# A change to a kernel

A Trainium2 kernel in raw Bass. Each change is traced through the code before it is run; then its result is given, and at the end why.

## The inputs

From the reference program:

~~~python
kernel_name = 'mk_adj_preln_d2_adj_r2_35f4e7'
~~~

The reference program's inputs, by name, type and shape:

~~~text
x: float32 [16, 512, 128]
adj: int32 [16, 512, 512]
L0_gnn_w_rel1: float32 [2, 128, 128]
L0_gnn_w_root1: float32 [128, 128]
L0_gnn_b1: float32 [128]
L0_gnn_w_rel2: float32 [2, 128, 128]
L0_gnn_w_root2: float32 [128, 128]
L0_gnn_b2: float32 [128]
L1_gnn_a_0: float32 [128, 1]
L1_gnn_a_1: float32 [128, 1]
L1_gnn_a_2: float32 [128, 1]
L1_gnn_a_3: float32 [128, 1]
~~~

## The kernel

This version passes the check below. Parts that the changes do not touch are left out, as marked.

~~~python
from contextlib import ExitStack
import concourse.bass as bass
from concourse import mybir
P = 128
BATCHES, NODES, DIM = 16, 512, 128
TILES = NODES // P
RELATION = 1
LN_EPS = 1e-5
SLOPE = 0.2
NEG_INF = -9e15
AWAY = -NEG_INF / SLOPE
KINDS = 4
UNROLL = 4
WEIGHTS = 5 + KINDS
VCOLS = DIM + 2
F32 = mybir.dt.float32
F32R = mybir.dt.float32r
BF16 = mybir.dt.bfloat16
I32 = mybir.dt.int32
ALU = mybir.AluOpType
ACT = mybir.ActivationFunctionType
def build(nc, x, adj, w_rel1, w_root1, b1, w_rel2, w_root2, b2, a_k, out):
# ... lines 23 to 25 left out
    with ExitStack() as ctx:
        def sb(name, shape, dt=F32):
            return ctx.enter_context(nc.sbuf_tensor(name, [P] + shape, dt))
        def ring(name, n, shape, dt=F32):
            return [sb(f"{name}{i}", shape, dt) for i in range(n)]
        def bank(name):
            return ctx.enter_context(nc.psum_tensor(name, [P, 512], F32))
        def sem(name):
            return ctx.enter_context(nc.semaphore(name))
        ident = sb("ident", [P])
        away_ident = sb("away_ident", [P], BF16)
        ones_bf = sb("ones_bf", [2], BF16)
# ... lines 38 to 41 left out
        a_cols = sb("a_cols", [KINDS])
# ... lines 43 to 50 left out
        unmask = ring("unmask", UNROLL, [TILES, NODES], BF16)
# ... lines 52 to 62 left out
        hT = sb("hT", [NODES])
        agg1T = sb("agg1T", [NODES])
        e1T = sb("e1T", [NODES])
        a1T = sb("a1T", [NODES])
# ... lines 67 to 69 left out
        agg2T = sb("agg2T", [NODES])
        e2 = sb("e2", [TILES, DIM])
        x_minus_1 = ring("x_minus_1", 2, [TILES, DIM])
        q2 = sb("q2", [TILES, DIM])
        x2 = ring("x2", UNROLL, [TILES, DIM])
        stats2 = ring("stats2", 2, [TILES, 6])
        mean_var2 = ring("mean_var2", 2, [TILES, 2])
        neg_mean2 = ring("neg_mean2", 2, [TILES])
        var_eps2 = ring("var_eps2", 2, [TILES])
        rstd2 = ring("rstd2", 2, [TILES])
        z2 = ring("z2", 2, [TILES, DIM])
        h3 = ring("h3", 2, [TILES, VCOLS])
        h3T = ring("h3T", 2, [NODES])
        g3T = ring("g3T", 2, [NODES])
        t4 = ring("t4", 2, [NODES])
        score = ring("score", 2, [NODES])
        row_max = ring("row_max", 2, [TILES])
        shifted = ring("shifted", 2, [NODES])
        probT = ring("probT", 2, [TILES, P])
        inv_sum = ring("inv_sum", 2, [TILES])
        y_out = ring("y_out", 2, [TILES, DIM])
        above_1 = sb("above_1", [TILES, NODES], BF16)
        above_sums = sb("above_sums", [BATCHES])
# ... lines 93 to 96 left out
        gnn_a, gnn_c, gnn_b = bank("gnn_a"), bank("gnn_c"), bank("gnn_b")
        score_ps = [bank("score_ps0"), bank("score_ps1")]
        probT_ps = [bank("probT_ps0"), bank("probT_ps1")]
        value_ps = bank("value_ps")
        kind_ps = [score_ps[0], score_ps[1], gnn_a, gnn_c]
# ... lines 102 to 105 left out
        s_ident0, s_ident, s_away, s_const = sem("s_ident0"), sem("s_ident"), sem("s_away"), sem("s_const")
        s_b2, s_b2hi, s_b2parts = sem("s_b2"), sem("s_b2hi"), sem("s_b2parts")
        s_mask, s_unmask = sem("s_mask"), sem("s_unmask")
        s_stats1, s_mv1, s_lnin1 = sem("s_stats1"), sem("s_mv1"), sem("s_lnin1")
        s_rstd1, s_z1, s_hhi, s_hlo = sem("s_rstd1"), sem("s_z1"), sem("s_hhi"), sem("s_hlo")
        s_deg, s_degmax, s_invdeg = sem("s_deg"), sem("s_degmax"), sem("s_invdeg")
        s_bc, s_invbc = sem("s_bc"), sem("s_invbc")
        s_zT, s_hT, s_agg1, s_agg1T = sem("s_zT"), sem("s_hT"), sem("s_agg1"), sem("s_agg1T")
        s_v1, s_e1, s_a1, s_y1T = sem("s_v1"), sem("s_e1"), sem("s_a1"), sem("s_y1T")
        s_y1, s_y1hi, s_y1lo = sem("s_y1"), sem("s_y1hi"), sem("s_y1lo")
        s_agg2, s_agg2T, s_v2, s_e2 = sem("s_agg2"), sem("s_agg2T"), sem("s_v2"), sem("s_e2")
        s_xm1, s_q2, s_x2 = sem("s_xm1"), sem("s_q2"), sem("s_x2")
        s_stats2, s_mv2, s_lnin2 = sem("s_stats2"), sem("s_mv2"), sem("s_lnin2")
        s_rstd2, s_z2, s_h3, s_z2T = sem("s_rstd2"), sem("s_z2"), sem("s_h3"), sem("s_z2T")
        s_h3T, s_g3T = sem("s_h3T"), sem("s_g3T")
        s_score, s_t4, s_max, s_shift = sem("s_score"), sem("s_t4"), sem("s_max"), sem("s_shift")
        s_shiftT, s_prob, s_value = sem("s_shiftT"), sem("s_prob"), sem("s_value")
        s_invsum, s_y = sem("s_invsum"), sem("s_y")
        s_above = sem("s_above")
        s_kept = [sem(f"s_kept{i}") for i in range(UNROLL)]
        s_asum, s_atotal, s_kinds = sem("s_asum"), sem("s_atotal"), sem("s_kinds")
        r_in, r_unmask, r_out = sem("r_in"), sem("r_unmask"), sem("r_out")
        r_stats, r_mv, r_lnin, r_rstd = sem("r_stats"), sem("r_mv"), sem("r_lnin"), sem("r_rstd")
        r_z, r_h3, r_zT, r_h3T, r_g = sem("r_z"), sem("r_h3"), sem("r_zT"), sem("r_h3T"), sem("r_g")
# ... lines 130 to 132 left out
        def nth(b, k=1, per=1):
            loop, off = b
            return loop * (UNROLL * per) + (off * per + k)
        def arrivals(b, slots):
            loop, off = b
            return loop * (UNROLL // slots * 16) + 16 * (off // slots + 1)
        def wait_alone(eng, s_held, *waits):
            waits = [(s_done, v if isinstance(v, int) else eng.to_reg(v)) for s_done, v in waits]
            eng.wait_ge(s_held, 1)
            for s_done, v in waits:
                eng.wait_ge(s_done, v)
        def ago(b, n):
            return (b[0], b[1] - n)
        def has(b, n):
            return not isinstance(b[0], int) or b[1] >= n
        def steps(eng, step):
            for s in range(-1, 3):
                step(s, 0)
            with eng.Fori(0, 3) as loop:
                for u in range(3, 3 + UNROLL):
                    step(u, loop)
            for s in range(15, BATCHES + 2):
                step(s, 0)
        def stages(s, loop):
            found = [(loop, s + 1), (loop, s), (loop, s - 1), (loop, s - 2)]
            if isinstance(loop, int):
                found = [b if 0 <= b[1] < BATCHES else None for b in found]
            return found
        def second_pass(eng, batch):
            eng.wait_ge(s_kinds, 1)
            found = eng.value_load(other_kinds[0:1, 0:1], min_val=0, max_val=1)
            with eng.If_ne(eng.to_reg(found), 0):
                with eng.Fori(0, BATCHES) as i:
                    batch(i)
        def count(i, k=1, per=1):
            return i * per + k
        block = ctx.enter_context(nc.Block())
        @block.sync
        def _(sp):
            def load(b, first=False):
                loop, off = b
                row = loop * UNROLL + off
                if has(b, UNROLL):
                    sp.wait_ge(s_xm1, nth(ago(b, UNROLL)))
                sp.dma_start(x_in[off % UNROLL][:], x_tiles[bass.ds(row, 1), :, :, :].rearrange("b p t d -> (b p) t d")
                             ).then_inc(s_x[off % UNROLL], 16)
                if has(b, 2):
                    sp.wait_ge(s_mask, nth(ago(b, 2)))
                    sp.wait_ge(s_above, nth(ago(b, 2)))
                sp.dma_start(adj_in[off % 2][:], adj_tiles[bass.ds(row, 1), :, :, :].rearrange("b p t n -> (b p) t n")
                             ).then_inc(s_adj[off % 2], 16)
            def store(b):
                loop, off = b
                sp.wait_ge(s_x2, nth(b))
                sp.dma_start(x2_kept[:, bass.ds(loop * UNROLL + off, 1), :, :].rearrange("p b t d -> p (b t) d"),
                             x2[off % UNROLL][:]).then_inc(s_kept[off % UNROLL], 16)
                sp.wait_ge(s_y, nth(b, TILES, TILES))
                sp.dma_start(out_tiles[bass.ds(loop * UNROLL + off, 1), :, :, :].rearrange("b p t d -> (b p) t d"),
                             y_out[off % 2][:]).then_inc(s_out[off % 2], 16)
# ... lines 192 to 201 left out
            def step(s, loop):
                ahead, _, _, att = [(loop, s + 2), None, None, (loop, s - 2)]
                if not isinstance(loop, int) or ahead[1] < BATCHES:
                    load(ahead)
                if not isinstance(loop, int) or att[1] >= 0:
                    store(att)
# ... lines 208 to 215 left out
            for i in range(2):
                sp.wait_ge(s_out[i], 16 * BATCHES // 2)
            for i in range(UNROLL):
                sp.wait_ge(s_kept[i], 16 * BATCHES // UNROLL)
            def batch(i):
                sp.dma_start(adj_in[0][:], adj_tiles[bass.ds(i, 1), :, :, :].rearrange("b p t n -> (b p) t n")
                             ).then_inc(r_in, 16)
                sp.dma_start(x2[0][:], x2_kept[:, bass.ds(i, 1), :, :].rearrange("p b t d -> p (b t) d")
                             ).then_inc(r_in, 16)
                sp.wait_ge(r_y, count(i, TILES, TILES))
                sp.dma_start(out_tiles[bass.ds(i, 1), :, :, :].rearrange("b p t d -> (b p) t d"),
                             y_out[0][:]).then_inc(r_out, 16)
                wait_alone(sp, s_kinds, (r_out, count(i, 16, 16)))
            second_pass(sp, batch)
        @block.gpsimd
        def _(pool):
            nc.gpsimd.memset(ident[:], 0.0).then_inc(s_ident0, 1)
            nc.gpsimd.memset(minus_half[:], -0.5)
            pool.wait_ge(s_ident0, 1)
            nc.gpsimd.affine_select(out=ident[:], in_=ident[:], compare_op=ALU.not_equal, fill=1.0, base=0,
                                    pattern=[[-1, P]], channel_multiplier=1).then_inc(s_ident, 1)
            def step(s, loop):
                load, gnn1, gnn2, att = stages(s, loop)
                if gnn2:
                    nc.gpsimd.tensor_scalar(x_minus_1[gnn2[1] % 2][:], x_in[gnn2[1] % UNROLL][:], 1.0, -1.0,
                                            ALU.mult, ALU.add).then_inc(s_xm1, 1)
                if load:
                    slot, slot2 = load[1] % UNROLL, load[1] % 2
                    pool.wait_ge(s_x[slot], arrivals(load, UNROLL))
                    pool.wait_ge(s_lnin1, nth(load))
                    nc.gpsimd.tensor_tensor(rstd1[slot2][:], var_eps1[slot2][:], minus_half[:],
                                            ALU.pow).then_inc(s_rstd1, 1)
                    z1_free = []
                    if has(load, 2):
                        z1_free = [(s_hlo, nth(ago(load, 2))), (s_zT, nth(ago(load, 2)))]
                    wait_alone(pool, s_ident, (s_rstd1, nth(load)), *z1_free)
                    for t in range(TILES):
                        last = nc.gpsimd.tensor_scalar(z1[slot2][:, t, :], x_in[slot][:, t, :],
# ... lines 254 to 257 left out
                    if has(load, UNROLL):
                        unmask_free = [(s_score, nth(ago(load, UNROLL), TILES, TILES))]
                    wait_alone(pool, s_ident, (s_mask, nth(load)), *unmask_free)
                    nc.gpsimd.tensor_scalar(unmask[slot][:], mask[slot][:].bitcast(F32), 1.0, -1.0,
                                            ALU.mult, ALU.add).then_inc(s_unmask, 1)
                if gnn2:
                    slot2 = gnn2[1] % 2
                    pool.wait_ge(s_lnin2, nth(gnn2))
                    nc.gpsimd.tensor_tensor(rstd2[slot2][:], var_eps2[slot2][:], minus_half[:],
                                            ALU.pow).then_inc(s_rstd2, 1)
                    wait_alone(pool, s_ident, (s_rstd2, nth(gnn2)), (s_x2, nth(gnn2)))
                    for t in range(TILES):
                        last = nc.gpsimd.tensor_scalar(z2[slot2][:, t, :], x2[gnn2[1] % UNROLL][:, t, :],
                                                       neg_mean2[slot2][:, t:t + 1], rstd2[slot2][:, t:t + 1],
                                                       ALU.add, ALU.mult)
                    last.then_inc(s_z2, 1)
            steps(pool, step)
            def batch(i):
                pool.wait_ge(r_lnin, count(i))
                nc.gpsimd.tensor_tensor(rstd2[0][:], var_eps2[0][:], minus_half[:], ALU.pow).then_inc(r_rstd, 1)
                wait_alone(pool, s_ident, (r_rstd, count(i)))
                for t in range(TILES):
                    last = nc.gpsimd.tensor_scalar(z2[0][:, t, :], x2[0][:, t, :], neg_mean2[0][:, t:t + 1],
                                                   rstd2[0][:, t:t + 1], ALU.add, ALU.mult)
                last.then_inc(r_z, 1)
            second_pass(pool, batch)
        @block.scalar
        def _(act):
            act.wait_ge(s_const, 1)
            def step(s, loop):
                load, gnn1, gnn2, att = stages(s, loop)
                if isinstance(loop, int) and s == 0:
                    act.wait_ge(s_weights, WEIGHTS * 16)
                def t4_of(t):
                    act.wait_ge(s_score, nth(att, t + 1, TILES))
                    if t >= 2 or has(att, 1):
                        act.wait_ge(s_max, nth(att, t + 1 - 2, TILES))
                    nc.scalar.activation(t4[t % 2][:], score_ps[t % 2][:], ACT.Relu,
                                         scale=(1 - SLOPE) / SLOPE).then_inc(s_t4, 1)
                def exp_of(t):
                    act.wait_ge(s_shiftT, nth(att, t + 1, TILES))
                    if t >= 2 or has(att, 1):
                        act.wait_ge(s_value, nth(att, t + 1 - 2, TILES))
                    nc.scalar.activation(probT[t % 2][:], probT_ps[t % 2][:], ACT.Exp).then_inc(s_prob, 1)
                if gnn2:
                    act.wait_ge(s_y1, nth(gnn2))
                    if has(gnn2, 1):
                        act.wait_ge(s_agg2, nth(ago(gnn2, 1)))
                    nc.scalar.activation(y1_hi[:], gnn_b[:], ACT.Copy).then_inc(s_y1hi, 1)
                if att:
                    t4_of(0)
                    t4_of(1)
                    exp_of(0)
                if gnn1:
                    act.wait_ge(s_bc, nth(gnn1))
                    if has(gnn1, 2):
                        act.wait_ge(s_agg2T, nth(ago(gnn1, 2)))
                    nc.scalar.activation(inv_deg_bc[gnn1[1] % 2][:], gnn_a[:], ACT.Copy).then_inc(s_invbc, 1)
                if gnn1:
                    act.wait_ge(s_zT, nth(gnn1))
                    if has(gnn1, 1):
                        act.wait_ge(s_v1, nth(ago(gnn1, 1)))
                    nc.scalar.activation(hT[:], gnn_c[:], ACT.Relu).then_inc(s_hT, 1)
                if gnn2:
                    act.wait_ge(s_v2, nth(gnn2))
                    if has(gnn2, 1):
                        act.wait_ge(s_q2, nth(ago(gnn2, 1)))
                    nc.scalar.activation(e2[:], gnn_b[:], ACT.Exp).then_inc(s_e2, 1)
                if att:
                    exp_of(1)
                    t4_of(2)
                if load:
                    row, off = load[0] * UNROLL + load[1], load[1]
                    act.wait_ge(s_adj[off % 2], arrivals(load, 2))
                    if has(load, 1):
                        act.wait_ge(s_above, nth(ago(load, 1)))
                    nc.scalar.activation(above_1[:], adj_in[off % 2][:], ACT.Relu, bias=minus_one[:, 0:1],
                                         accum_out=above_sums[:, bass.ds(row, 1)]
# ... lines 336 to 339 left out
                if gnn1:
                    act.wait_ge(s_v1, nth(gnn1))
                    if has(gnn1, 1):
                        act.wait_ge(s_a1, nth(ago(gnn1, 1)))
                    nc.scalar.activation(e1T[:], gnn_c[:], ACT.Exp, bias=b1_col[:, 0:1]).then_inc(s_e1, 1)
                if att:
                    exp_of(3)
                if gnn2:
                    slot2 = gnn2[1] % 2
                    act.wait_ge(s_z2T, nth(gnn2))
                    if has(gnn2, 2):
                        act.wait_ge(s_score, nth(ago(gnn2, 2), TILES, TILES))
                    nc.scalar.activation(h3T[slot2][:], gnn_b[:], ACT.Relu).then_inc(s_h3T, 1)
                    act.wait_ge(s_h3T, nth(gnn2))
                    nc.scalar.activation(g3T[slot2][:], h3T[slot2][:], ACT.Copy,
                                         scale=a_cols[:, 0:1]).then_inc(s_g3T, 1)
            steps(act, step)
            g_k = [g3T[0], g3T[1], agg1T, agg2T]
            def batch(i):
                act.wait_ge(r_zT, count(i))
                nc.scalar.activation(h3T[0][:], gnn_b[:], ACT.Relu).then_inc(r_h3T, 1)
                act.wait_ge(r_h3T, count(i))
                for k in range(KINDS):
                    nc.scalar.activation(g_k[k][:], h3T[0][:], ACT.Copy, scale=a_cols[:, k:k + 1]).then_inc(r_g, 1)
                for t in range(TILES):
                    act.wait_ge(r_most, count(i, (t + 1) * KINDS, TILES * KINDS))
                    nc.scalar.activation(t4[0][:], score[0][:], ACT.Relu,
                                         scale=(1 - SLOPE) / SLOPE).then_inc(r_t4, 1)
                    act.wait_ge(r_shiftT, count(i, t + 1, TILES))
                    nc.scalar.activation(probT[0][:], probT_ps[0][:], ACT.Exp).then_inc(r_prob, 1)
            second_pass(act, batch)
        @block.vector
        def _(dve):
# ... lines 373 to 377 left out
            nc.vector.memset(h3[1][:], 1.0)
            dve.wait_ge(s_ident, 1)
            nc.vector.tensor_scalar(away_ident[:], ident[:], AWAY, None, ALU.mult)
            nc.vector.tensor_scalar(ones_r[:], ident[:], 0.0, 1.0, ALU.mult, ALU.add).then_inc(s_away, 1)
            def moments(src, stats, mean_var, neg_mean, var_eps, s_stats, s_mv, s_lnin, done):
                for t in range(TILES):
                    last = nc.vector.bn_stats(stats[:, t, :], src[:, t, :])
                last.then_inc(s_stats, 1)
                wait_alone(dve, s_const, (s_stats, done))
                for t in range(TILES):
                    last = nc.vector.bn_aggr(mean_var[:, t, :], stats[:, t, :])
                last.then_inc(s_mv, 1)
                dve.wait_ge(s_mv, done)
                nc.vector.tensor_scalar(neg_mean[:], mean_var[:, :, 0], -1.0, None, ALU.mult)
                nc.vector.tensor_scalar(var_eps[:], mean_var[:, :, 1], LN_EPS, None, ALU.add).then_inc(s_lnin, 1)
            def split_b2():
                dve.wait_ge(s_b2, 32)
                dve.wait_ge(s_const, 1)
                nc.vector.tensor_scalar(b2_hi[:], b2_rows[:], 1.0, None, ALU.mult)
                nc.vector.tensor_scalar(b2_parts[:], b2_rows[:], 1.0, None, ALU.mult).then_inc(s_b2hi, 1)
                dve.wait_ge(s_b2hi, 1)
                nc.vector.tensor_tensor(b2_parts[32:64, :], b2_rows[32:64, :], b2_hi[32:64, :].bitcast(F32),
                                        ALU.subtract).then_inc(s_b2parts, 1)
            def step(s, loop):
                load, gnn1, gnn2, att = stages(s, loop)
# ... lines 403 to 405 left out
                def max_of(t):
                    wait_alone(dve, s_const, (s_t4, nth(att, t + 1, TILES)))
                    nc.vector.tensor_tensor_reduce(
                        out=score[t % 2][:], in0=score_ps[t % 2][:], in1=t4[t % 2][:], scale=SLOPE,
                        scalar=-3e38, op0=ALU.add, op1=ALU.max,
                        accum_out=row_max[att[1] % 2][:, t:t + 1]).then_inc(s_max, 1)
                    dve.wait_ge(s_max, nth(att, t + 1, TILES))
                    if t >= 2 or has(att, 1):
                        dve.wait_ge(s_shiftT, nth(att, t + 1 - 2, TILES))
                    nc.vector.tensor_scalar(shifted[t % 2][:], score[t % 2][:], row_max[att[1] % 2][:, t:t + 1],
                                            None, ALU.subtract).then_inc(s_shift, 1)
                def out_of(t):
                    slot2 = att[1] % 2
                    if t == 0 and has(att, 2):
                        dve.wait_ge(s_out[slot2], arrivals(ago(att, 2), 2))
                    dve.wait_ge(s_value, nth(att, t + 1, TILES))
                    nc.vector.reciprocal(inv_sum[slot2][:, t:t + 1], value_ps[:, DIM:DIM + 1]).then_inc(s_invsum, 1)
                    dve.wait_ge(s_invsum, nth(att, t + 1, TILES))
                    nc.vector.scalar_tensor_tensor(out=y_out[slot2][:, t, :], in0=value_ps[:, 0:DIM],
                                                   scalar=inv_sum[slot2][:, t:t + 1],
                                                   in1=x2[att[1] % UNROLL][:, t, :],
                                                   op0=ALU.mult, op1=ALU.add).then_inc(s_y, 1)
                if gnn2:
                    dve.wait_ge(s_y1hi, nth(gnn2))
# ... lines 430 to 444 left out
                if gnn2:
                    dve.wait_ge(s_agg2, nth(gnn2))
                    dve.wait_ge(s_invbc, nth(gnn2))
                    nc.vector.tensor_tensor(agg2T[:], gnn_b[:], inv_deg_bc[gnn2[1] % 2][:],
                                            ALU.mult).then_inc(s_agg2T, 1)
                if load:
                    slot, slot2 = load[1] % UNROLL, load[1] % 2
                    dve.wait_ge(s_x[slot], arrivals(load, UNROLL))
                    if has(load, 2):
                        dve.wait_ge(s_z1, nth(ago(load, 2)))
                    moments(x_in[slot], stats1[slot2], mean_var1[slot2], neg_mean1[slot2], var_eps1[slot2],
                            s_stats1, s_mv1, s_lnin1, nth(load))
                if load:
                    slot, slot2 = load[1] % UNROLL, load[1] % 2
                    dve.wait_ge(s_adj[slot2], arrivals(load, 2))
                    if has(load, UNROLL):
                        dve.wait_ge(s_agg2, nth(ago(load, UNROLL)))
                        dve.wait_ge(s_unmask, nth(ago(load, UNROLL)))
                    nc.vector.tensor_scalar(mask[slot][:], adj_in[slot2][:], 1.0, None,
                                            ALU.is_equal).then_inc(s_mask, 1)
                if gnn2:
# ... lines 466 to 471 left out
                    if has(gnn2, UNROLL):
                        dve.wait_ge(s_kept[gnn2[1] % UNROLL], arrivals(ago(gnn2, UNROLL), UNROLL))
                    nc.vector.scalar_tensor_tensor(out=x2[gnn2[1] % UNROLL][:], in0=gnn_b[:].rearrange("p (t d) -> p t d", t=TILES),
                                                   scalar=0.0, in1=q2[:], op0=ALU.max, op1=ALU.add).then_inc(s_x2, 1)
                if att:
                    out_of(0)
                if gnn2:
                    slot2 = gnn2[1] % 2
                    dve.wait_ge(s_x2, nth(gnn2))
                    moments(x2[gnn2[1] % UNROLL], stats2[slot2], mean_var2[slot2], neg_mean2[slot2],
                            var_eps2[slot2], s_stats2, s_mv2, s_lnin2, nth(gnn2))
                if att:
                    max_of(2)
                if gnn1:
                    dve.wait_ge(s_agg1, nth(gnn1))
                    dve.wait_ge(s_invbc, nth(gnn1))
                    nc.vector.tensor_tensor(agg1T[:], gnn_a[:], inv_deg_bc[gnn1[1] % 2][:],
                                            ALU.mult).then_inc(s_agg1T, 1)
                if att:
                    out_of(1)
                    max_of(3)
                if load:
                    slot2 = load[1] % 2
                    dve.wait_ge(s_z1, nth(load))
                    if has(load, 2):
                        dve.wait_ge(s_agg1, nth(ago(load, 2)))
                    nc.vector.tensor_scalar(h_hi[slot2][:], z1[slot2][:], 0.0, None, ALU.max).then_inc(s_hhi, 1)
                    dve.wait_ge(s_hhi, nth(load))
                    nc.vector.scalar_tensor_tensor(out=h_lo[slot2][:], in0=z1[slot2][:], scalar=0.0,
                                                   in1=h_hi[slot2][:].bitcast(F32), op0=ALU.max,
                                                   op1=ALU.subtract).then_inc(s_hlo, 1)
                if gnn2:
                    dve.wait_ge(s_z2, nth(gnn2))
                    if has(gnn2, 2):
                        dve.wait_ge(s_value, nth(ago(gnn2, 2), TILES, TILES))
                    nc.vector.tensor_scalar(h3[gnn2[1] % 2][:, :, 0:DIM], z2[gnn2[1] % 2][:], 0.0, None,
                                            ALU.max).then_inc(s_h3, 1)
                if att:
                    out_of(2)
                if gnn1:
                    slot2 = gnn1[1] % 2
                    dve.wait_ge(s_e1, nth(gnn1))
                    nc.vector.tensor_scalar(a1T[:], e1T[:], 1.0, -1.0, ALU.min, ALU.add).then_inc(s_a1, 1)
                    dve.wait_ge(s_a1, nth(gnn1))
                    if has(gnn1, 2):
                        dve.wait_ge(s_v2, nth(ago(gnn1, 2)))
                    nc.vector.scalar_tensor_tensor(out=y1T[slot2][:], in0=gnn_c[:], scalar=b1_col[:, 0:1],
                                                   in1=a1T[:], op0=ALU.add, op1=ALU.max).then_inc(s_y1T, 1)
                if att:
                    out_of(3)
                if isinstance(loop, int) and s == BATCHES:
                    dve.wait_ge(s_above, BATCHES)
                    nc.vector.reduce_max(above_sum[:], above_sums[:], mybir.AxisListType.X).then_inc(s_asum, 1)
            steps(dve, step)
            dve.wait_ge(s_atotal, 1)
            nc.vector.tensor_scalar(other_kinds[0:1, :], gnn_a[0:1, 0:1], 1.0, None, ALU.min).then_inc(s_kinds, 1)
            def batch(i):
                dve.wait_ge(r_in, count(i, 32, 32))
                for k in range(KINDS):
                    nc.vector.tensor_scalar(unmask[k][:], adj_in[0][:], float(k + 1), -1.0,
                                            ALU.is_equal, ALU.add).then_inc(r_unmask, 1)
                moments(x2[0], stats2[0], mean_var2[0], neg_mean2[0], var_eps2[0], r_stats, r_mv, r_lnin, count(i))
                dve.wait_ge(r_z, count(i))
                nc.vector.tensor_scalar(h3[0][:, :, 0:DIM], z2[0][:], 0.0, None, ALU.max).then_inc(r_h3, 1)
                for t in range(TILES):
                    dve.wait_ge(r_score, count(i, t + 1, TILES))
                    nc.vector.tensor_copy(score[0][:], kind_ps[0][:]).then_inc(r_most, 1)
                    for k in range(1, KINDS):
                        dve.wait_ge(r_most, count(i, t * KINDS + k, TILES * KINDS))
                        nc.vector.tensor_tensor(score[0][:], kind_ps[k][:], score[0][:], ALU.max).then_inc(r_most, 1)
                    wait_alone(dve, s_const, (r_t4, count(i, t + 1, TILES)))
                    nc.vector.tensor_tensor_reduce(
                        out=score[1][:], in0=score[0][:], in1=t4[0][:], scale=SLOPE, scalar=-3e38,
                        op0=ALU.add, op1=ALU.max, accum_out=row_max[0][:, t:t + 1]).then_inc(r_max, 1)
                    dve.wait_ge(r_max, count(i, t + 1, TILES))
                    nc.vector.tensor_scalar(shifted[0][:], score[1][:], row_max[0][:, t:t + 1], None,
                                            ALU.subtract).then_inc(r_shift, 1)
                    dve.wait_ge(r_value, count(i, t + 1, TILES))
                    nc.vector.reciprocal(inv_sum[0][:, t:t + 1], value_ps[:, DIM:DIM + 1]).then_inc(r_inv, 1)
                    dve.wait_ge(r_inv, count(i, t + 1, TILES))
                    nc.vector.scalar_tensor_tensor(out=y_out[0][:, t, :], in0=value_ps[:, 0:DIM],
                                                   scalar=inv_sum[0][:, t:t + 1], in1=x2[0][:, t, :],
                                                   op0=ALU.mult, op1=ALU.add).then_inc(r_y, 1)
            second_pass(dve, batch)
        @block.tensor
        def _(pe):
            pe.wait_ge(s_away, 1)
            pe.wait_ge(s_ident, 1)
            def tiled(t):
                return slice(t * P, (t + 1) * P)
            def step(s, loop):
                load, gnn1, gnn2, att = stages(s, loop)
                if isinstance(loop, int) and s == 0:
                    pe.wait_ge(s_b2parts, 1)
                    pe.wait_ge(s_weights, WEIGHTS * 16)
                def score_of(t):
                    slot, slot2 = att[1] % UNROLL, att[1] % 2
                    if t == 0:
                        pe.wait_ge(s_unmask, nth(att))
                        pe.wait_ge(s_g3T, nth(att))
                    if t >= 2 or has(att, 1):
                        pe.wait_ge(s_max, nth(att, t + 1 - 2, TILES))
                    nc.tensor.matmul(score_ps[t % 2][:], away_ident[:], unmask[slot][:, t, :],
                                     start=True, stop=False)
                    nc.tensor.matmul(score_ps[t % 2][:], g3T[slot2][:, tiled(t)], h3T[slot2][:],
                                     start=False, stop=True).then_inc(s_score, 1)
                def shiftT_of(t):
                    pe.wait_ge(s_shift, nth(att, t + 1, TILES))
                    if t >= 2 or has(att, 1):
                        pe.wait_ge(s_prob, nth(att, t + 1 - 2, TILES))
                    for j in range(TILES):
                        last = nc.tensor.transpose(probT_ps[t % 2][:, tiled(j)], shifted[t % 2][:, tiled(j)], ident[:])
                    last.then_inc(s_shiftT, 1)
                def value_of(t):
                    pe.wait_ge(s_prob, nth(att, t + 1, TILES))
                    if t == 0:
                        pe.wait_ge(s_h3, nth(att))
                    if t >= 1 or has(att, 1):
                        pe.wait_ge(s_y, nth(att, t + 1 - 1, TILES))
                    for j in range(TILES):
                        last = nc.tensor.matmul(value_ps[:, 0:VCOLS], probT[t % 2][:, j, :],
                                                h3[att[1] % 2][:, j, :], start=(j == 0), stop=(j == TILES - 1))
                    last.then_inc(s_value, 1)
                def aggregate(ps, parts, masks, s_done):
                    steps_left = [(part, t) for part in parts for t in range(TILES)]
                    for n, (part, t) in enumerate(steps_left):
                        last = nc.tensor.matmul(ps[:], part[:, t, :], masks[:, t, :], start=(n == 0),
                                                stop=(n == len(steps_left) - 1))
                    last.then_inc(s_done, 1)
                if gnn2:
                    pe.wait_ge(s_y1T, nth(gnn2))
                    if has(gnn2, 1):
                        pe.wait_ge(s_h3T, nth(ago(gnn2, 1)))
                    for t in range(TILES):
                        last = nc.tensor.transpose(gnn_b[:, tiled(t)], y1T[gnn2[1] % 2][:, tiled(t)], ident[:])
                    last.then_inc(s_y1, 1)
                if att:
                    score_of(0)
                if att:
                    score_of(1)
                if gnn2:
                    pe.wait_ge(s_y1hi, nth(gnn2))
                    pe.wait_ge(s_y1lo, nth(gnn2))
                    aggregate(gnn_b, (y1_hi, y1_lo), mask[gnn2[1] % UNROLL], s_agg2)
                if att:
                    shiftT_of(0)
                if gnn1:
                    pe.wait_ge(s_invdeg, nth(gnn1))
# ... lines 620 to 623 left out
                if gnn1:
                    pe.wait_ge(s_z1, nth(gnn1))
                    if has(gnn1, 1):
                        pe.wait_ge(s_y1T, nth(ago(gnn1, 1)))
                    for t in range(TILES):
                        last = nc.tensor.transpose(gnn_c[:, tiled(t)], z1[gnn1[1] % 2][:, t, :], ident[:])
# ... lines 630 to 652 left out
                if gnn1:
                    pe.wait_ge(s_hT, nth(gnn1))
                    nc.tensor.matmul(gnn_c[:], w_root1_sb[:], hT[:], start=True, stop=False)
                    pe.wait_ge(s_agg1T, nth(gnn1))
                    nc.tensor.matmul(gnn_c[:], w_rel1_sb[:], agg1T[:], start=False, stop=True).then_inc(s_v1, 1)
                if att:
                    value_of(2)
                    shiftT_of(3)
                if gnn2:
                    pe.wait_ge(s_z2, nth(gnn2))
                    pe.wait_ge(s_x2, nth(gnn2))
                    for t in range(TILES):
                        last = nc.tensor.transpose(gnn_b[:, tiled(t)], z2[gnn2[1] % 2][:, t, :], ident[:])
                    last.then_inc(s_z2T, 1)
                if load:
                    slot = load[1] % UNROLL
                    pe.wait_ge(s_unmask, nth(load))
                    if has(load, 1):
                        pe.wait_ge(s_agg1T, nth(ago(load, 1)))
                    for j in range(TILES):
                        for t in range(TILES):
                            last = nc.tensor.matmul(gnn_a[:, 2 * j:2 * j + 2], unmask[slot][:, t, tiled(j)],
                                                    ones_bf[:], start=(t == 0), stop=(t == TILES - 1))
                    last.then_inc(s_deg, 1)
                if att:
                    value_of(3)
                if isinstance(loop, int) and s == BATCHES + 1:
                    pe.wait_ge(s_asum, 1)
                    pe.wait_ge(s_agg1T, BATCHES)
                    nc.tensor.matmul(gnn_a[0:1, 0:1], above_sum[:], ones_col[:], start=True,
                                     stop=True).then_inc(s_atotal, 1)
            steps(pe, step)
            g_k = [g3T[0], g3T[1], agg1T, agg2T]
            def batch(i):
                pe.wait_ge(r_z, count(i))
                for t in range(TILES):
                    last = nc.tensor.transpose(gnn_b[:, tiled(t)], z2[0][:, t, :], ident[:])
                last.then_inc(r_zT, 1)
                pe.wait_ge(r_unmask, count(i, KINDS, KINDS))
                pe.wait_ge(r_g, count(i, KINDS, KINDS))
                pe.wait_ge(r_h3, count(i))
                for t in range(TILES):
                    if t > 0:
                        pe.wait_ge(r_most, count(i, t * KINDS, TILES * KINDS))
                    for k in range(KINDS):
                        nc.tensor.matmul(kind_ps[k][:], away_ident[:], unmask[k][:, t, :], start=True, stop=False)
                        last = nc.tensor.matmul(kind_ps[k][:], g_k[k][:, tiled(t)], h3T[0][:],
                                                start=False, stop=True)
                    last.then_inc(r_score, 1)
                    pe.wait_ge(r_shift, count(i, t + 1, TILES))
                    for j in range(TILES):
                        last = nc.tensor.transpose(probT_ps[0][:, tiled(j)], shifted[0][:, tiled(j)], ident[:])
                    last.then_inc(r_shiftT, 1)
                    pe.wait_ge(r_prob, count(i, t + 1, TILES))
                    if t > 0:
                        pe.wait_ge(r_y, count(i, t, TILES))
                    for j in range(TILES):
                        last = nc.tensor.matmul(value_ps[:, 0:VCOLS], probT[0][:, j, :], h3[0][:, j, :],
                                                start=(j == 0), stop=(j == TILES - 1))
                    last.then_inc(r_value, 1)
            second_pass(pe, batch)
_INS = ['x', 'adj', 'L0_gnn_w_rel1', 'L0_gnn_w_root1', 'L0_gnn_b1', 'L0_gnn_w_rel2', 'L0_gnn_w_root2',
        'L0_gnn_b2']
_KINDS = ['L1_gnn_a_0', 'L1_gnn_a_1', 'L1_gnn_a_2', 'L1_gnn_a_3']
def kernel(**inputs):
# ... lines 718 to 723 left out
    for name in _INS + _KINDS:
        a = _np.ascontiguousarray(inputs[name])
        arrays[f"in_{name}"] = a
        args.append(nc.dram_tensor(f"in_{name}", a.shape, _mybir.dt.from_np(a.dtype), kind="ExternalInput").ap())
    out = nc.dram_tensor("out", (BATCHES, NODES, DIM), F32, kind="ExternalOutput").ap()
# ... lines 729 to 732 left out
~~~

## The check

Each version is built for the chip and then run in the instruction-level simulator with its race detector on. The run must end, and the outputs must be finite and agree with the reference within bounds. A version can fail by a data race, a semaphore race, a deadlock, NaN or inf, wrong values, a read of memory that it has not written, or a refusal by the build. The simulator fills memory that was never written with NaN and refuses most reads of bytes that still belong to an earlier tile.

## Change 1, to the kernel above

~~~diff
--- before.py
+++ after.py
@@ -77,10 +77,12 @@
         neg_mean2 = ring("neg_mean2", 2, [TILES])
         var_eps2 = ring("var_eps2", 2, [TILES])
         rstd2 = ring("rstd2", 2, [TILES])
-        z2 = ring("z2", 2, [TILES, DIM])
+        z2 = sb("z2", [TILES, DIM])
         h3 = ring("h3", 2, [TILES, VCOLS])
-        h3T = ring("h3T", 2, [NODES])
-        g3T = ring("g3T", 2, [NODES])
+        h3T_hi = ring("h3T_hi", 2, [NODES], F32R)
+        h3T_lo = ring("h3T_lo", 2, [NODES], F32R)
+        g3T_hi = ring("g3T_hi", 2, [NODES], F32R)
+        g3T_lo = ring("g3T_lo", 2, [NODES], F32R)
         t4 = ring("t4", 2, [NODES])
         score = ring("score", 2, [NODES])
         row_max = ring("row_max", 2, [TILES])
@@ -116,8 +118,9 @@
         s_agg2, s_agg2T, s_v2, s_e2 = sem("s_agg2"), sem("s_agg2T"), sem("s_v2"), sem("s_e2")
         s_xm1, s_q2, s_x2 = sem("s_xm1"), sem("s_q2"), sem("s_x2")
         s_stats2, s_mv2, s_lnin2 = sem("s_stats2"), sem("s_mv2"), sem("s_lnin2")
-        s_rstd2, s_z2, s_h3, s_z2T = sem("s_rstd2"), sem("s_z2"), sem("s_h3"), sem("s_z2T")
-        s_h3T, s_g3T = sem("s_h3T"), sem("s_g3T")
+        s_rstd2, s_z2, s_h3, s_h3T = sem("s_rstd2"), sem("s_z2"), sem("s_h3"), sem("s_h3T")
+        s_h3Thi, s_h3Tlo = sem("s_h3Thi"), sem("s_h3Tlo")
+        s_g3Thi, s_g3Tlo = sem("s_g3Thi"), sem("s_g3Tlo")
         s_score, s_t4, s_max, s_shift = sem("s_score"), sem("s_t4"), sem("s_max"), sem("s_shift")
         s_shiftT, s_prob, s_value = sem("s_shiftT"), sem("s_prob"), sem("s_value")
         s_invsum, s_y = sem("s_invsum"), sem("s_y")
@@ -265,9 +268,10 @@
                     pool.wait_ge(s_lnin2, nth(gnn2))
                     nc.gpsimd.tensor_tensor(rstd2[slot2][:], var_eps2[slot2][:], minus_half[:],
                                             ALU.pow).then_inc(s_rstd2, 1)
-                    wait_alone(pool, s_ident, (s_rstd2, nth(gnn2)), (s_x2, nth(gnn2)))
+                    z2_free = [(s_h3, nth(ago(gnn2, 1)))] if has(gnn2, 1) else []
+                    wait_alone(pool, s_ident, (s_rstd2, nth(gnn2)), (s_x2, nth(gnn2)), *z2_free)
                     for t in range(TILES):
-                        last = nc.gpsimd.tensor_scalar(z2[slot2][:, t, :], x2[gnn2[1] % UNROLL][:, t, :],
+                        last = nc.gpsimd.tensor_scalar(z2[:, t, :], x2[gnn2[1] % UNROLL][:, t, :],
                                                        neg_mean2[slot2][:, t:t + 1], rstd2[slot2][:, t:t + 1],
                                                        ALU.add, ALU.mult)
                     last.then_inc(s_z2, 1)
@@ -277,7 +281,7 @@
                 nc.gpsimd.tensor_tensor(rstd2[0][:], var_eps2[0][:], minus_half[:], ALU.pow).then_inc(r_rstd, 1)
                 wait_alone(pool, s_ident, (r_rstd, count(i)))
                 for t in range(TILES):
-                    last = nc.gpsimd.tensor_scalar(z2[0][:, t, :], x2[0][:, t, :], neg_mean2[0][:, t:t + 1],
+                    last = nc.gpsimd.tensor_scalar(z2[:, t, :], x2[0][:, t, :], neg_mean2[0][:, t:t + 1],
                                                    rstd2[0][:, t:t + 1], ALU.add, ALU.mult)
                 last.then_inc(r_z, 1)
             second_pass(pool, batch)
@@ -346,21 +350,20 @@
                     exp_of(3)
                 if gnn2:
                     slot2 = gnn2[1] % 2
-                    act.wait_ge(s_z2T, nth(gnn2))
+                    act.wait_ge(s_h3T, nth(gnn2))
                     if has(gnn2, 2):
                         act.wait_ge(s_score, nth(ago(gnn2, 2), TILES, TILES))
-                    nc.scalar.activation(h3T[slot2][:], gnn_b[:], ACT.Relu).then_inc(s_h3T, 1)
-                    act.wait_ge(s_h3T, nth(gnn2))
-                    nc.scalar.activation(g3T[slot2][:], h3T[slot2][:], ACT.Copy,
-                                         scale=a_cols[:, 0:1]).then_inc(s_g3T, 1)
+                    nc.scalar.activation(h3T_hi[slot2][:], gnn_a[:], ACT.Copy).then_inc(s_h3Thi, 1)
+                    nc.scalar.activation(g3T_hi[slot2][:], gnn_a[:], ACT.Copy,
+                                         scale=a_cols[:, 0:1]).then_inc(s_g3Thi, 1)
             steps(act, step)
-            g_k = [g3T[0], g3T[1], agg1T, agg2T]
+            h3T, g_k = hT, [a1T, e1T, agg1T, agg2T]
             def batch(i):
                 act.wait_ge(r_zT, count(i))
-                nc.scalar.activation(h3T[0][:], gnn_b[:], ACT.Relu).then_inc(r_h3T, 1)
+                nc.scalar.activation(h3T[:], gnn_b[:], ACT.Relu).then_inc(r_h3T, 1)
                 act.wait_ge(r_h3T, count(i))
                 for k in range(KINDS):
-                    nc.scalar.activation(g_k[k][:], h3T[0][:], ACT.Copy, scale=a_cols[:, k:k + 1]).then_inc(r_g, 1)
+                    nc.scalar.activation(g_k[k][:], h3T[:], ACT.Copy, scale=a_cols[:, k:k + 1]).then_inc(r_g, 1)
                 for t in range(TILES):
                     act.wait_ge(r_most, count(i, (t + 1) * KINDS, TILES * KINDS))
                     nc.scalar.activation(t4[0][:], score[0][:], ACT.Relu,
@@ -504,7 +507,7 @@
                     dve.wait_ge(s_z2, nth(gnn2))
                     if has(gnn2, 2):
                         dve.wait_ge(s_value, nth(ago(gnn2, 2), TILES, TILES))
-                    nc.vector.tensor_scalar(h3[gnn2[1] % 2][:, :, 0:DIM], z2[gnn2[1] % 2][:], 0.0, None,
+                    nc.vector.tensor_scalar(h3[gnn2[1] % 2][:, :, 0:DIM], z2[:], 0.0, None,
                                             ALU.max).then_inc(s_h3, 1)
                 if att:
                     out_of(2)
@@ -517,6 +520,17 @@
                         dve.wait_ge(s_v2, nth(ago(gnn1, 2)))
                     nc.vector.scalar_tensor_tensor(out=y1T[slot2][:], in0=gnn_c[:], scalar=b1_col[:, 0:1],
                                                    in1=a1T[:], op0=ALU.add, op1=ALU.max).then_inc(s_y1T, 1)
+                if gnn2:
+                    slot2 = gnn2[1] % 2
+                    dve.wait_ge(s_h3Thi, nth(gnn2))
+                    if has(gnn2, 2):
+                        dve.wait_ge(s_score, nth(ago(gnn2, 2), TILES, TILES))
+                    nc.vector.tensor_tensor(h3T_lo[slot2][:], gnn_a[:], h3T_hi[slot2][:].bitcast(F32),
+                                            ALU.subtract).then_inc(s_h3Tlo, 1)
+                    dve.wait_ge(s_g3Thi, nth(gnn2))
+                    nc.vector.scalar_tensor_tensor(out=g3T_lo[slot2][:], in0=gnn_a[:], scalar=a_cols[:, 0:1],
+                                                   in1=g3T_hi[slot2][:].bitcast(F32), op0=ALU.mult,
+                                                   op1=ALU.subtract).then_inc(s_g3Tlo, 1)
                 if att:
                     out_of(3)
                 if isinstance(loop, int) and s == BATCHES:
@@ -532,7 +546,7 @@
                                             ALU.is_equal, ALU.add).then_inc(r_unmask, 1)
                 moments(x2[0], stats2[0], mean_var2[0], neg_mean2[0], var_eps2[0], r_stats, r_mv, r_lnin, count(i))
                 dve.wait_ge(r_z, count(i))
-                nc.vector.tensor_scalar(h3[0][:, :, 0:DIM], z2[0][:], 0.0, None, ALU.max).then_inc(r_h3, 1)
+                nc.vector.tensor_scalar(h3[0][:, :, 0:DIM], z2[:], 0.0, None, ALU.max).then_inc(r_h3, 1)
                 for t in range(TILES):
                     dve.wait_ge(r_score, count(i, t + 1, TILES))
                     nc.vector.tensor_copy(score[0][:], kind_ps[0][:]).then_inc(r_most, 1)
@@ -567,13 +581,19 @@
                 def score_of(t):
                     slot, slot2 = att[1] % UNROLL, att[1] % 2
                     if t == 0:
-                        pe.wait_ge(s_unmask, nth(att))
-                        pe.wait_ge(s_g3T, nth(att))
+                        pe.wait_ge(s_h3Tlo, nth(att))
+                        pe.wait_ge(s_g3Thi, nth(att))
                     if t >= 2 or has(att, 1):
                         pe.wait_ge(s_max, nth(att, t + 1 - 2, TILES))
                     nc.tensor.matmul(score_ps[t % 2][:], away_ident[:], unmask[slot][:, t, :],
                                      start=True, stop=False)
-                    nc.tensor.matmul(score_ps[t % 2][:], g3T[slot2][:, tiled(t)], h3T[slot2][:],
+                    nc.tensor.matmul(score_ps[t % 2][:], g3T_hi[slot2][:, tiled(t)], h3T_hi[slot2][:],
+                                     start=False, stop=False)
+                    nc.tensor.matmul(score_ps[t % 2][:], g3T_hi[slot2][:, tiled(t)], h3T_lo[slot2][:],
+                                     start=False, stop=False)
+                    if t == 0:
+                        pe.wait_ge(s_g3Tlo, nth(att))
+                    nc.tensor.matmul(score_ps[t % 2][:], g3T_lo[slot2][:, tiled(t)], h3T_hi[slot2][:],
                                      start=False, stop=True).then_inc(s_score, 1)
                 def shiftT_of(t):
                     pe.wait_ge(s_shift, nth(att, t + 1, TILES))
@@ -601,12 +621,24 @@
                 if gnn2:
                     pe.wait_ge(s_y1T, nth(gnn2))
                     if has(gnn2, 1):
-                        pe.wait_ge(s_h3T, nth(ago(gnn2, 1)))
+                        pe.wait_ge(s_x2, nth(ago(gnn2, 1)))
                     for t in range(TILES):
                         last = nc.tensor.transpose(gnn_b[:, tiled(t)], y1T[gnn2[1] % 2][:, tiled(t)], ident[:])
                     last.then_inc(s_y1, 1)
                 if att:
                     score_of(0)
+                if gnn1:
+                    slot = gnn1[1] % UNROLL
+                    pe.wait_ge(s_unmask, nth(gnn1))
+                    if has(gnn1, 2):
+                        pe.wait_ge(s_g3Tlo, nth(ago(gnn1, 2)))
+                    elif has(gnn1, 1):
+                        pe.wait_ge(s_agg1T, nth(ago(gnn1, 1)))
+                    for j in range(TILES):
+                        for t in range(TILES):
+                            last = nc.tensor.matmul(gnn_a[:, 2 * j:2 * j + 2], unmask[slot][:, t, tiled(j)],
+                                                    ones_bf[:], start=(t == 0), stop=(t == TILES - 1))
+                    last.then_inc(s_deg, 1)
                 if att:
                     score_of(1)
                 if gnn2:
@@ -659,34 +691,25 @@
                     value_of(2)
                     shiftT_of(3)
                 if gnn2:
-                    pe.wait_ge(s_z2, nth(gnn2))
-                    pe.wait_ge(s_x2, nth(gnn2))
+                    pe.wait_ge(s_h3, nth(gnn2))
+                    if gnn1:
+                        pe.wait_ge(s_agg1T, nth(gnn1))
                     for t in range(TILES):
-                        last = nc.tensor.transpose(gnn_b[:, tiled(t)], z2[gnn2[1] % 2][:, t, :], ident[:])
-                    last.then_inc(s_z2T, 1)
-                if load:
-                    slot = load[1] % UNROLL
-                    pe.wait_ge(s_unmask, nth(load))
-                    if has(load, 1):
-                        pe.wait_ge(s_agg1T, nth(ago(load, 1)))
-                    for j in range(TILES):
-                        for t in range(TILES):
-                            last = nc.tensor.matmul(gnn_a[:, 2 * j:2 * j + 2], unmask[slot][:, t, tiled(j)],
-                                                    ones_bf[:], start=(t == 0), stop=(t == TILES - 1))
-                    last.then_inc(s_deg, 1)
+                        last = nc.tensor.transpose(gnn_a[:, tiled(t)], h3[gnn2[1] % 2][:, t, 0:DIM], ident[:])
+                    last.then_inc(s_h3T, 1)
                 if att:
                     value_of(3)
                 if isinstance(loop, int) and s == BATCHES + 1:
                     pe.wait_ge(s_asum, 1)
-                    pe.wait_ge(s_agg1T, BATCHES)
+                    pe.wait_ge(s_g3Tlo, BATCHES)
                     nc.tensor.matmul(gnn_a[0:1, 0:1], above_sum[:], ones_col[:], start=True,
                                      stop=True).then_inc(s_atotal, 1)
             steps(pe, step)
-            g_k = [g3T[0], g3T[1], agg1T, agg2T]
+            h3T, g_k = hT, [a1T, e1T, agg1T, agg2T]
             def batch(i):
                 pe.wait_ge(r_z, count(i))
                 for t in range(TILES):
-                    last = nc.tensor.transpose(gnn_b[:, tiled(t)], z2[0][:, t, :], ident[:])
+                    last = nc.tensor.transpose(gnn_b[:, tiled(t)], z2[:, t, :], ident[:])
                 last.then_inc(r_zT, 1)
                 pe.wait_ge(r_unmask, count(i, KINDS, KINDS))
                 pe.wait_ge(r_g, count(i, KINDS, KINDS))
@@ -696,7 +719,7 @@
                         pe.wait_ge(r_most, count(i, t * KINDS, TILES * KINDS))
                     for k in range(KINDS):
                         nc.tensor.matmul(kind_ps[k][:], away_ident[:], unmask[k][:, t, :], start=True, stop=False)
-                        last = nc.tensor.matmul(kind_ps[k][:], g_k[k][:, tiled(t)], h3T[0][:],
+                        last = nc.tensor.matmul(kind_ps[k][:], g_k[k][:, tiled(t)], h3T[:],
                                                 start=False, stop=True)
                     last.then_inc(r_score, 1)
                     pe.wait_ge(r_shift, count(i, t + 1, TILES))
~~~

### Trace

1. The diff, in order.
- `z2` shrinks from a ring of 2 to one buffer. `h3T`/`g3T` become four F32R rings: `h3T_hi`, `h3T_lo`, `g3T_hi`, `g3T_lo`.
- Semaphores `s_z2T` and `s_g3T` go; `s_h3T` now counts a PE transpose; `s_h3Thi`, `s_h3Tlo`, `s_g3Thi`, `s_g3Tlo` are added.
- Pool: the z2 write gains a wait on `s_h3`; its second pass uses the single `z2`.
- ACT: two copies read `gnn_a`. Its second pass uses `hT` and `[a1T, e1T, agg1T, agg2T]`.
- DVE: h3 reads the single `z2`; two new ops read `gnn_a` and write the lo halves.
- PE: `score_of` has three F32R products; the y1T transpose waits on `s_x2`; deg moves from the load stage to gnn1; the h3 transpose targets `gnn_a`; final wait is `s_g3Tlo`; second pass is renamed.

2. Space. `z2` gives back 2048 bytes; four more 2048-byte rows add 8192. Net growth is 6144 bytes per partition. The declarations are partly left out (kernel), so no total is formed; the growth is small.

3. Is the single `z2` safe? For batch n, Pool waits `(s_h3, nth(ago(gnn2, 1)))`, so DVE has read batch n-1. The main-pass PE now transposes `h3[...][:, t, 0:DIM]`, not `z2`, so DVE is the only reader. For batch 0, `has` is false and nothing is pending. In the second pass PE and DVE both read `z2`; Pool's next write needs `r_lnin`, which follows `r_in` of the next trip. SP issues that load after `r_out`, hence after all of `r_y`. Safe.

4. Life of `gnn_a` in middle step s=5 (load 6, gnn1 5, gnn2 4, att 3). PE writes deg(5), later the broadcast and agg1(5), then h3T(4). Deg waits `s_g3Tlo` for `ago(gnn1, 2)` = batch 3, value 4. The DVE op that increments it waited `s_g3Thi`, so all four reads of h3T(3) are over. The h3T(4) transpose waits `s_agg1T` for batch 5, value 6, the last read of agg1(5).

5. Edge trips. s=0: deg(0) has no predecessor. s=1: the `elif` waits `s_agg1T` ≥ 1; h3T(0) follows later. s=2: `s_g3Tlo` ≥ 1. s=16: gnn1 is None, so h3T(15) has no `s_agg1T` wait; are reads of h3T(14) over? `score_of(0)` with att 14 earlier waited `s_g3Tlo` ≥ 15. s=17: the total waits `s_g3Tlo` ≥ 16. All ends hold.

6. Was deg moved past its consumer? `pe.wait_ge(s_invdeg, nth(gnn1))` comes after `shiftT_of(0)`, later than the new deg. DVE's degree maximum lies in left-out lines (partly left out: kernel, step). The earlier arrangement put deg(load) late in PE's step, behind waits on DVE's x2, so a reader early in DVE's step had to concern gnn1. deg(gnn1) needs only `s_unmask` from the preceding step and `s_g3Tlo(att)`, so no cycle shows.

7. Removed waits. `score_of` loses `s_unmask`; PE waited on it for the same batch at deg, two steps earlier. The y1T transpose loses the ACT read of `gnn_b` as its guard; `gnn_b` now ends with the x2 read by DVE, and `s_x2(ago 1)` covers that. ACT's e2 read precedes it through q2.

8. Deadlock around the tail. DVE's h3 comes before `out_of(2)`, then y1T, then the lo ops, then `out_of(3)`. PE: `value_of(2)`, `shiftT_of(3)`, h3T (needs `s_h3`, `s_agg1T`, both earlier on DVE), `value_of(3)`. ACT: e1T, `exp_of(3)`, the hi copies. DVE's `s_h3Thi` wait needs ACT behind shiftT(3), which needs max_of(3), issued earlier on DVE. `out_of(3)` needs `value_of(3)`, which waits on nothing after it. No cycle.

9. Slot reuse. For batch 4, ACT overwrites slot 0 of the hi rings after `s_score` of batch 2 reaches 12. Those PE matmuls waited on both lo semaphores, so the DVE reads of hi(2) are over as well. The lo rings carry the same `s_score` wait. `h3` slot reuse waits `s_value` two batches back; PE's transpose precedes those value matmuls, and the Trainium skill states in its TensorE page that matmuls complete in program order.

10. Operands and values. The DVE ops take one PSUM input (`gnn_a`) and one SBUF input starting at partition 0. `a_cols` is read by DVE without its own `s_weights` wait, but `s_g3Thi` follows ACT's wait for all nine weights. F32R hi/lo with a bitcast subtraction matches `h_hi`/`h_lo`. Only lo×lo is dropped, far below softmax tolerance. The three products accumulate with `start=False` after one `start=True`.

11. Who touches `gnn_a` at the same time on two engines? ACT issues `h3T_hi` with `.then_inc(s_h3Thi, 1)`, then at once `activation(g3T_hi[slot2][:], gnn_a[:], ...)`. DVE waits only `dve.wait_ge(s_h3Thi, nth(gnn2))` and, with the `s_score` wait met long before, issues `tensor_tensor(h3T_lo[slot2][:], gnn_a[:], ...)`. The `s_g3Thi` wait stands after that op. So from s=1, batch 0, ACT's second read and DVE's first read of the same 2 KiB bank, all quadrants, start on the same event with nothing between them.

12. Is that a conflict though both only read? The Trainium skill's PSUM page says two engines on one bank and quadrant at once collide, ScalarE read against VectorE read included, with wrong data for the readers. In the printed passing code, ACT and DVE reads of a bank are chained: `t4_of` before `max_of` by `s_t4`, e1T before y1T by `s_e1`. This pair is the only unchained one seen. A detector limited to pairs with a write would let it through.

13. Second pass. `hT`, `a1T`, `e1T`, `agg1T`, `agg2T` are F32 of [NODES], free after `s_kinds`, which follows all main-pass PE work. ACT writes them before PE's `r_g` wait. Clean.

14. Weighing. Ordering, slots, ends and values all close. One place stays open: the unordered ACT and DVE reads of bank `gnn_a`, met in step 1 on nearly any schedule. Whether the check counts two reads as a bank conflict decides it; the forecast leans slightly to a reported conflict, with a pass almost as likely.

Verdict before the run: it fails with a data race (chance of passing: 48 in 100).

### Result

The version failed with a data race.

~~~text
PsumBankConflict: PSUM bank conflict (core 0): DVE READ(gnn_a) and the earlier Activation READ(gnn_a) both use PSUM bank 0, partitions 0-31, and nothing orders them: the earlier instruction is Activation instruction #13 and engine DVE is only synchronized with Activation instructions through #12.
Prior Instruction I-591 : ACT Activation out=[dt.float32r@g3T_hi0_set:[[512, 128], [1, 512]]] in=[dt.float32@gnn_a_set:[[512, 128], [1, 512]], 0, dt.float32@a_cols_set:[[4, 128], [1, 1]], 0] func=ActivationFunctionType.Copy  update:S[s_g3Thi]++1
Current Instruction I-1193 : DVE TensorTensor wait:S[s_h3Thi]>=1 out=[dt.float32r@h3T_lo0_set:[[512, 128], [1, 512]]] in=[dt.float32@gnn_a_set:[[512, 128], [1, 512]], dt.float32@h3T_hi0_set:[[512, 128], [1, 512]]] op=AluOpType.subtract  update:S[s_h3Tlo]++1
~~~

## Trying a fix

Step 11 found this fault, and step 12 the rule behind it. I-591 is the `g3T_hi` copy, Activation #13; I-1193 is the `h3T_lo` subtraction, whose wait `s_h3Thi`>=1 covers only #12. The `s_g3Thi` wait has to stand before that subtraction.

~~~diff
--- before.py
+++ after.py
@@ -524,9 +524,9 @@
                     slot2 = gnn2[1] % 2
                     dve.wait_ge(s_h3Thi, nth(gnn2))
+                    dve.wait_ge(s_g3Thi, nth(gnn2))
                     if has(gnn2, 2):
                         dve.wait_ge(s_score, nth(ago(gnn2, 2), TILES, TILES))
                     nc.vector.tensor_tensor(h3T_lo[slot2][:], gnn_a[:], h3T_hi[slot2][:].bitcast(F32),
                                             ALU.subtract).then_inc(s_h3Tlo, 1)
-                    dve.wait_ge(s_g3Thi, nth(gnn2))
                     nc.vector.scalar_tensor_tensor(out=g3T_lo[slot2][:], in0=gnn_a[:], scalar=a_cols[:, 0:1],
                                                    in1=g3T_hi[slot2][:].bitcast(F32), op0=ALU.mult,
~~~

Both ACT reads of `gnn_a` now finish before either DVE read starts, and the next PE write there still waits for `s_g3Tlo`. The moved wait adds no cycle, because ACT issues `g3T_hi` directly after `h3T_hi` with no wait between. No count or space changes. The remaining risk is a second fault in the moved degree matmuls or the second pass, partly behind left-out lines; a pass is much likelier. Chance of passing: 88 in 100.

The patched version passed the check.

The run confirms that the moved `s_g3Thi` wait cures the fault: both ACT reads of `gnn_a` end before DVE's first. The patched version was not run on a chip. It gives up the overlap of the `g3T_hi` copy with the `h3T_lo` subtraction, which was the fault itself, and keeps the rest of the change. The printed lines show no other place to mend.

## Why change 1 failed

The deciding rule is on the Trainium skill's PSUM page: two engines may not use one bank and quadrant at once, two reads included. Before the change `g3T` was computed from `h3T` in SBUF, so ACT read the transpose once and DVE did not read it. A chip would be harmed where the reads overlap: the page measured this pairing raising the error on 20/20 executes, with colliding readers mostly getting wrong data.

The trace in hindsight. Steps 11 and 12 decided it: they name the pair and the missing order.

Step 11 is false in "start on the same event": `g3T_hi` has no wait of its own in the printed code and simply follows `h3T_hi` on ACT; only DVE waits on `s_h3Thi`. For batch 0 its "`s_score` wait met long before" does not exist, since `has(gnn2, 2)` is false.

The counts recheck: 6144 bytes, `s_g3Tlo` 4, `s_agg1T` 6, `s_score` 12.

Step 6 rested on the left-out degree maximum, and step 7's "through q2" on left-out lines. Step 10's claim that DVE has no `s_weights` wait of its own also rested on them, since the start of DVE's `step` is left out; the `s_g3Thi` wait is enough either way.

The doubt in steps 12 and 14, whether two reads count, is settled: they do. The patched version keeps everything else, so the check raises no objection to the rest.

To carry over. When two engines use the same quadrant of one PSUM bank, check that something orders each access of the one against each access of the other, whichever comes first and even if both are reads. A wait for the result of one access does not cover a later access that the same engine makes to that bank.
